# A change to a kernel

A Trainium2 kernel in raw Bass. Each change is traced through the code before it is run; then its result is given, and at the end why.

## The inputs

From the reference program:

~~~python
kernel_name = 'mk_lm_tower_d2_tok_ids512_r4_9d9d85'
~~~

The reference program's inputs, by name, type and shape:

~~~text
x: int32 [8, 256]
L0_tok_embed: float32 [8000, 128]
L0_tok_Wq: float32 [4, 128, 128]
L0_tok_bq: float32 [4, 128]
L0_tok_Wk: float32 [4, 128, 128]
L0_tok_bk: float32 [4, 128]
L0_tok_Wv: float32 [4, 128, 128]
L0_tok_bv: float32 [4, 128]
L0_tok_Wo: float32 [4, 128, 128]
L0_tok_bo: float32 [4, 128]
L0_tok_W1: float32 [4, 128, 512]
L0_tok_b1: float32 [4, 512]
L0_tok_W2: float32 [4, 512, 128]
L0_tok_b2: float32 [4, 128]
L0_tok_g1: float32 [4, 128]
L0_tok_be1: float32 [4, 128]
L0_tok_g2: float32 [4, 128]
L0_tok_be2: float32 [4, 128]
L0_tok_gf: float32 [128]
L0_tok_bf: float32 [128]
L0_attn_norm_gamma: float32 [128]
L0_attn_norm_beta: float32 [128]
L0_attn_w_qkv: float32 [128, 48]
L0_attn_w_out: float32 [16, 128]
L0_attn_b_out: float32 [128]
L0_attn_w_conv: float32 [1, 1, 33, 1]
L0_ffn_pin_w: float32 [256, 128]
L0_ffn_pin_b: float32 [128]
L0_ffn_router_w: float32 [128, 8]
L0_ffn_router_b: float32 [8]
L0_ffn_w1: float32 [8, 128, 512]
L0_ffn_b1: float32 [8, 512]
L0_ffn_w2: float32 [8, 512, 128]
L0_ffn_b2: float32 [8, 128]
L0_ffn_pout_w: float32 [128, 256]
L0_ffn_pout_b: float32 [256]
L0_ffn_ln_g: float32 [128]
L0_ffn_ln_b: float32 [128]
L1_attn_Wq: float32 [8, 128, 128]
L1_attn_bq: float32 [8, 128]
L1_attn_Wk: float32 [8, 128, 128]
L1_attn_bk: float32 [8, 128]
L1_attn_Wv: float32 [8, 128, 128]
L1_attn_bv: float32 [8, 128]
L1_attn_Wo: float32 [1024, 128]
L1_ffn_r_w1: float32 [128, 32]
L1_ffn_r_b1: float32 [32]
L1_ffn_r_w2: float32 [32, 3]
L1_ffn_r_b2: float32 [3]
L1_ffn_wq0: float32 [128, 128]
L1_ffn_wk0: float32 [128, 128]
L1_ffn_wv0: float32 [128, 128]
L1_ffn_wo0: float32 [128, 128]
L1_ffn_wq1: float32 [128, 128]
L1_ffn_wk1: float32 [128, 64]
L1_ffn_wv1: float32 [128, 64]
L1_ffn_wo1: float32 [128, 128]
L1_ffn_wq2: float32 [128, 128]
L1_ffn_wk2: float32 [128, 16]
L1_ffn_wv2: float32 [128, 16]
L1_ffn_wo2: float32 [128, 128]
~~~

## The kernel

This version passes the check below. Parts that the changes do not touch are left out, as marked.

~~~python
from contextlib import ExitStack
import concourse.bass as bass
from concourse import mybir
class Names:
    pass
F32 = mybir.dt.float32
BF16 = mybir.dt.bfloat16
I32 = mybir.dt.int32
ACT = mybir.ActivationFunctionType
ALU = mybir.AluOpType
AX = mybir.AxisListType
P = 128
B, S, D = 8, 256, 128
TOK = B * S
TILES = TOK // P
PAIRS = B // 2
PW = 2 * S
H, DK = 8, 16
SLOT = 32
EPS = 1e-5
# ... lines 21 to 28 left out
        self.eng, self.sem, self.n = eng, sem, 0
# ... lines 30 to 33 left out
    def wait(self, n=None):
        self.eng.wait_ge(self.sem, self.n if n is None else n)
    def step(self, ins):
        self.mark(ins)
        self.wait()
def bank_turns(order, uses):
    turns, n = {}, 0
    for item in order:
        for key in uses(item):
# ... lines 43 to 46 left out
    end, pairs = (B, PAIRS) if last else (3 * B, 3 * PAIRS)
# ... lines 48 to 84 left out
    order = [("A", 0), ("V", 0), ("A", 1), ("V", 1)]
# ... lines 86 to 93 left out
    kind, at = item[0], item[1]
# ... lines 95 to 98 left out
    if kind in ("V", "MT", "T1", "T2", "C1", "C2", "C4", "C5"):
        return [(kind, at)]
    return []
def emit_stages(nc, m, w, sem, ffn, order, out_dram=None):
    turn = bank_turns(order, bank_uses)
    at_turn = {v: k for k, v in turn.items()}
    index, made = {}, {}
    for item in order:
        kind = item[:2] if item[0] == "N" else item[0]
# ... lines 108 to 115 left out
    for item in order:
# ... lines 117 to 122 left out
        if key in turn:
            bank, n = turn[key]
            eng.wait_ge(sem["lin_ready"][bank], n + 1)
    def done(eng, name, key, each=1, more=0):
        if key in index:
            eng.wait_ge(sem[name], each * (index[key] + 1) - more)
    def read_out(key):
        kind, at = key[0], key[1]
# ... lines 131 to 138 left out
        if kind in ("C1", "C4") and ffn:
# ... lines 140 to 143 left out
        bank, n = turn[key]
        if n:
            eng.wait_ge(*read_out(at_turn[(bank, n - 1)]))
    with nc.Block() as block:
# ... lines 148 to 177 left out
                    sp.wait_ge(sem["xT_ready"], index[("C5", at)] + 1)
# ... lines 179 to 396 left out
                                   ).then_inc(sem["xT_ready"], 1)
        @block.vector
        def _(dve):
# ... lines 400 to 432 left out
            for item in order:
# ... lines 434 to 441 left out
                elif kind == "V":
# ... lines 443 to 450 left out
                    src = lin(key)[:, :].rearrange("p (a h d) -> p a h d", a=4, h=H)
# ... lines 452 to 475 left out
                elif kind == "T1":
                    key = ("T1", at)
                    bank_ready(dve, key)
                    src = lin(key)[:, :].rearrange("p (a c) -> p a c", c=SLOT)
# ... lines 480 to 505 left out
        def _(pool):
            chain = Link(pool, sem["pool_chain"])
            for item in order:
                kind, at = item[0], item[1]
                if kind == "A":
# ... lines 511 to 519 left out
                    if ffn:
# ... lines 521 to 523 left out
                        R = m.R[:, 4 * (g % PAIRS):4 * (g % PAIRS) + 4, :]
# ... lines 525 to 534 left out
                elif kind == "N":
                    kind, at = item[1:]
                    R = m.R[:, 4 * (at % PAIRS):4 * (at % PAIRS) + 4, :]
# ... lines 538 to 546 left out
def emit_norms(nc, m, sem, kinds, res=None, final=None, affine=None, turn=True):
# ... lines 548 to 553 left out
    last = kinds[-1]
    stats, mv, vareps, rstd, nmean = m.norm_scratch
    with nc.Block() as block:
# ... lines 557 to 565 left out
        def _(dve):
            chain = Link(dve, sem["dve_chain"])
            def finish(n):
# ... lines 569 to 574 left out
                T, R = group(m.T, g), group(m.R, g)
# ... lines 576 to 579 left out
                    dve.tensor_tensor(R, T, bc4(final[1]), ALU.add).then_inc(sem["h_ready"], 1)
                else:
                    dve.wait_ge(sem["bias_added"], g + 1)
                    dve.tensor_tensor(R, R, T, ALU.add).then_inc(sem["h_ready"], 1)
            for n, (k, g) in enumerate(items):
                if k == "X" and len(kinds) > 1:
                    dve.wait_ge(sem["h_ready"], g + 1)
# ... lines 587 to 602 left out
        def _(pool):
# ... lines 604 to 606 left out
                pool.tensor_tensor(group(m.R, g), group(m.R, g), bc4(final[1]), ALU.add).then_inc(sem["bias_added"], 1)
            for n, (k, g) in enumerate(items):
# ... lines 609 to 616 left out
                if k == last and res is not None and res != "x":
                    R = group(m.R, g)
# ... lines 619 to 625 left out
                    pe.wait_ge(sem["xT_ready"], g - 1)
# ... lines 627 to 630 left out
        def _(act):
# ... lines 632 to 637 left out
                                   ).then_inc(sem["xT_ready"], 1)
                else:
                    act.activation(out, m.bank[g % 2][:, :], ACT.Copy).then_inc(sem["xT_ready"], 1)
            for n, (k, g) in enumerate(items):
                act.wait_ge(sem["rstd_ready"], n + 1)
                if k == "N" and "F" in kinds:
                    act.wait_ge(sem["h_ready"], g + 1)
                for i in range(4):
                    ins = act.activation(group(dest[k], g)[:, i], group(source[k], g)[:, i], ACT.Identity,
                                         scale=rstd[:, n % 3, i:i + 1], bias=nmean[:, n % 3, i:i + 1])
                ins.then_inc(sem["xhat_ready"], 1)
                if turn and k == last and g:
                    turn_out(g - 1)
            if turn:
                turn_out(PAIRS - 1)
# ... lines 653 to 659 stand in the diff
PINV_ITERS = 6
KSIZE = 33
KROW = 32
EXPERTS = 8
FREQ = S // 2 + 1
MT_ = B * P
# ... lines 666 to 702 stand in the diff
    bank, before, last = {}, {}, {}
    start = order.index(("SC",))
    end = max(n for n, item in enumerate(order) if item[0] in INVERSE)
    turn = 0
    for n, item in enumerate(order):
        if item == ("SC",):
# ... lines 709 to 717 stand in the diff
        bank[item], before[item] = turn, last.get(turn)
        last[turn] = item
    return bank, before
def token_mixer(nc, m, t, f, sem, settle, banks, stack):
    def sb(name, shape, dt=F32):
        return stack.enter_context(nc.sbuf_tensor(name, shape, dt))
# ... lines 724 to 740 stand in the diff
    eye = sb("mx_eye", [P, P])
# ... lines 742 to 748 stand in the diff
    blocks = ((0, slice(0, LM)), (1, slice(LM, P)))
    pairof = lambda buf, g: buf[:, 4 * g:4 * g + 4, :]
    flat = lambda x: x.rearrange("p a d -> p (a d)")
    def bank_of(key):
        return banks[:, place[key], :]
    def pinv_bank(kind, hf):
        return banks[:, 2 * hf + (kind in ("B", "ZT")), 0:2 * P].rearrange("p (g n) -> p g n", g=2)
    def read_out(key):
# ... lines 757 to 767 stand in the diff
            for dst, src in ((rows[:, :, :], t.attn_rows.broadcast_to([P, 3, D])), (cols[:, :], t.attn_cols)):
                sp.dma_start(dst, src).then_inc(sem["mix_rows_loaded"], 16)
            for dst, src in ((wqkv[:, :], t.all["L0_attn_w_qkv"]), (wout[:, :], t.all["L0_attn_w_out"])):
                sp.dma_start(dst, src).then_inc(sem["mix_w_loaded"], 16)
# ... lines 772 to 781 left out
        def _(pe):
# ... lines 783 to 791 left out
            for item in order:
                kind, g = item[0], item[-1]
                if kind == "VO":
                    bank = use(item)
                    pe.wait_ge(sem["mix_w_loaded"], 32)
# ... lines 797 to 807 stand in the diff
                    pe.wait_ge(sem["xT_ready"], g + 1)
                    pe.wait_ge(sem["mix_consts"], 3)
                    pe.matmul(bank[0:KROW + DK, :], wqk[:, :], m.xT[:, g * PW:(g + 1) * PW], start=True, stop=True
                              ).then_inc(sem["qk_ready"], 1)
                elif kind == "VW":
                    bank = use(item)
                    pe.wait_ge(sem["vo_copied"], 2)
# ... lines 815 to 817 left out
                    ins.then_inc(sem["vw_ready"], 1)
# ... lines 819 to 825 left out
                elif kind == "S31":
                    bank = use(item)
                    for b2, p in blocks:
                        b = 2 * g + b2
                        pe.matmul(bank[p, 0:S], ql[:, b * LM:(b + 1) * LM], kT[:, b * S:(b + 1) * S], start=True, stop=True)
                    for kt in range(2):
                        for b2 in range(2):
                            b, c = 2 * g + b2, S + (2 * kt + b2) * LM
# ... lines 834 to 840 stand in the diff
                elif kind == "ET":
# ... lines 842 to 850 stand in the diff
                    pe.wait_ge(sem["e_copied"], 2 * g + 1)
                    pe.wait_ge(sem["vw_copied"], g + 1)
                    for b2, p in blocks:
                        for kt in range(2):
                            ins = pe.matmul(bank[p, 0:D], e3T[:, g, kt, p], vw[:, 4 * g + 2 * b2 + kt, :],
                                            start=(kt == 0), stop=(kt == 1))
                    ins.then_inc(sem["p_ready"], 1)
                elif kind == "CV":
                    bank = use(item)
                    pe.wait_ge(sem["mix_toep_loaded"], 16)
                    for b2 in range(2):
                        for qt in range(2):
                            for kt in range(2):
                                c = (2 * b2 + qt) * P
                                ins = pe.matmul(bank[:, c:c + P], toep[:, kt, qt * P:(qt + 1) * P], vw[:, 4 * g + 2 * b2 + kt, :],
                                                start=(kt == 0), stop=(kt == 1))
                    ins.then_inc(sem["conv_ready"], 1)
                elif kind == "SC":
                    for i in range(4):
                        pe.wait_ge(*read_out(before["inverse", i]))
                    pe.wait_ge(sem["a2T_copied"], PAIRS)
                    for hf in range(2):
                        product("A", hf, a2T, a2T).then_inc(sem["a_ready"], 1)
                elif kind == "A":
                    _, it, hf = item
                    pe.wait_ge(sem["z_ready"], 4 * it + 2 * hf - 3)
                    product("A", hf, a2T, z).then_inc(sem["a_ready"], 1)
                elif kind == "B":
                    _, it, hf = item
                    pe.wait_ge(sem["a_copied"], 2 * it + hf + 1)
                    if it:
                        pe.wait_ge(sem["z_ready"], 4 * it + 2 * hf - 2)
                    product("B", hf, a, a).then_inc(sem["b_ready"], 1)
# ... lines 884 to 886 left out
                elif kind == "Z":
                    _, it, hf = item
# ... lines 889 to 896 left out
                    pe.wait_ge(sem["z_ready"], 4 * (PINV_ITERS - 1) + g // 2 + 1)
                    pe.wait_ge(sem["p_copied"], g + 1)
                    pe.matmul(bank[:, 0:D], zT[:, g, :], pv[:, g, :], start=True, stop=True).then_inc(sem["w2_ready"], 1)
                elif kind == "Y":
                    bank = use(item)
                    pe.wait_ge(sem["w2_copied"], g + 1)
                    for qt in range(2):
                        ins = pe.matmul(bank[:, 2 * qt * P:2 * (qt + 1) * P], e1T[:, g, qt, :], w2[:, g, :], start=True, stop=True)
                    ins.then_inc(sem["y_ready"], 1)
                elif kind == "DF":
                    bank = use(item)
                    pe.wait_ge(sem["mix_fwd_loaded"], 16)
                    pe.wait_ge(sem["x_ready"], g // 2 + 1)
                    for kt in range(2):
                        ins = pe.matmul(bank[:, 0:2 * FREQ], X[:, 2 * g + kt, :], fwd[:, kt, :], start=(kt == 0), stop=(kt == 1))
                    ins.then_inc(sem["rf_ready"], 1)
# ... lines 913 to 926 stand in the diff
            act.wait_ge(sem["mix_rows_loaded"], 32)
            for item in order:
                kind, g = item[0], item[-1]
                if kind == "VO":
                    act.wait_ge(sem["vo_turned"], 1)
                    act.activation(wvT[:, :], bank_of(item)[0:DK, 0:P], ACT.Copy).then_inc(sem["vo_copied"], 1)
                    act.wait_ge(sem["vo_turned"], 2)
# ... lines 934 to 952 stand in the diff
                elif kind == "QK":
                    act.wait_ge(sem["qk_ready"], g + 1)
                    act.activation(qT[:, g * PW:(g + 1) * PW], bank_of(item)[0:DK, :], ACT.Copy, scale=DK ** -0.5 / LG
                                   ).then_inc(sem["q_copied"], 1)
                    act.activation(kT[:, g * PW:(g + 1) * PW], bank_of(item)[KROW:KROW + DK, :], ACT.Copy).then_inc(sem["q_copied"], 1)
                elif kind == "VW":
                    act.wait_ge(sem["vw_ready"], g + 1)
# ... lines 960 to 985 stand in the diff
                    act.wait_ge(sem["p_ready"], g + 1)
                    act.wait_ge(sem["all_max"], 2)
                    act.activation(pv[:, g, :], bank_of(item)[:, 0:D], ACT.Copy, scale=sums[:, g, 1:2]
                                   ).then_inc(sem["p_copied"], 1)
                elif kind in ("Z0", "A"):
                    for hf in range(2) if kind == "Z0" else (item[2],):
                        it = 0 if kind == "Z0" else item[1]
                        act.wait_ge(sem["a_ready"], 2 * it + hf + 1)
# ... lines 994 to 997 left out
                elif kind == "B":
                    _, it, hf = item
                    act.wait_ge(sem["g_ready"], 2 * it + hf + 1)
                    act.activation(gg[:, half[hf], :], pinv_bank("G", hf), ACT.Copy).then_inc(sem["g_copied"], 1)
                elif kind == "W2":
                    act.wait_ge(sem["w2_ready"], g + 1)
                    for b2, p in blocks:
                        ins = act.activation(w2[p, g, b2 * D:(b2 + 1) * D], bank_of(item)[p, 0:D], ACT.Copy)
                    ins.then_inc(sem["w2_copied"], 1)
                elif kind == "X":
# ... lines 1008 to 1020 stand in the diff
                    act.activation(f.hT[:, g * S:(g + 1) * S], bank_of(item)[:, 0:S], ACT.Identity, bias=pinb[:, 0:1]
                                   ).then_inc(sem["hT_ready"], 1)
                elif kind == "HN":
                    act.wait_ge(sem["h_psum"], PAIRS + 1)
                    act.activation(f.hT[:, MT_:MTOK], bank_of(item)[:, 0:B], ACT.Identity, bias=pinb[:, 0:1]).then_inc(sem["hT_ready"], 1)
        @block.vector
        def _(dve):
            chain = Link(dve, sem["mix_dve"])
            chain.step(dve.tensor_scalar(eye[:, :], m.ident[:, :], -3.75, None, ALU.mult))
            dve.memset(half8[:, :, :], -0.5)
            dve.memset(wqk[:, DK:KROW], 0.0).then_inc(sem["mix_consts"], 1)
            dve.wait_ge(sem["mix_w_loaded"], 32)
            dve.tensor_copy(wqk[:, 0:DK], wqkv[:, 0:DK])
# ... lines 1034 to 1043 stand in the diff
                h = half[hf]
                if kind == "A":
# ... lines 1046 to 1050 left out
                    dve.scalar_tensor_tensor(out=d[:, h, :], in0=pinv_bank("B", hf), scalar=-0.25, in1=a7[:, h, :], op0=ALU.mult, op1=ALU.add
                                             ).then_inc(sem["d_ready"], 1)
                else:
                    last = it == PINV_ITERS - 1
                    for i, (name, zz) in enumerate((("ZT", zT),) if last else (("Z", z), ("ZT", zT))):
                        dve.wait_ge(sem["zz_ready"], 4 * it + hf + 1 if last else 2 * n + i + 1)
                        dve.scalar_tensor_tensor(out=zz[:, h, :], in0=zz[:, h, :], scalar=3.25, in1=pinv_bank(name, hf),
                                                 op0=ALU.mult, op1=ALU.add).then_inc(sem["z_ready"], 1)
# ... lines 1059 to 1084 stand in the diff
                    for src, dst in ((qT, ql), (kT, kl)):
                        ins = dve.tensor_reduce(dst[:, 2 * g * LM:2 * (g + 1) * LM],
                                                src[:, g * PW:(g + 1) * PW].rearrange("p (n l) -> p n l", l=LG), AX.X, ALU.add)
                    ins.then_inc(sem["landmarks_ready"], 1)
                elif kind == "M2":
                    dve.wait_ge(sem["sim2_ready"], g + 1)
                    chain.step(dve.tensor_reduce(nmax[:, g, 5:6], bank_of(("S2", g))[:, 0:LM], AX.X, ALU.max, negate=True))
                    dve.tensor_scalar(nmax[:, g, 5:6], nmax[:, g, 5:6], 1.0 / LG, None, ALU.mult).then_inc(sem["max2_ready"], 1)
                elif kind == "M31":
# ... lines 1094 to 1096 left out
                    dve.tensor_reduce(nmax[:, g, 1:5], bank[:, S:2 * S].rearrange("p (i l) -> p i l", l=LM), AX.X, ALU.max, negate=True
                                      ).then_inc(sem["max31_ready"], 1)
                elif kind == "A2":
                    dve.wait_ge(sem["exp2_ready"], g + 1)
# ... lines 1101 to 1108 stand in the diff
                    chain.mark(dve.tensor_reduce(rowcol[:, 4 + g:5 + g], a2T[:, g, :], AX.X, ALU.add, apply_absolute_value=True))
                elif kind == "SC":
# ... lines 1111 to 1118 stand in the diff
                    dve.wait_ge(sem["all_max"], 1)
                    chain.step(dve.tensor_tensor(allmax[:, 2:3], allmax[:, 0:1], allmax[:, 1:2], ALU.mult))
# ... lines 1121 to 1128 left out
                elif kind == "CV":
                    dve.wait_ge(sem["bias_added"], g + 1)
                    dve.wait_ge(sem["conv_ready"], g + 1)
                    dve.tensor_tensor(flat(pairof(m.R, g)), flat(pairof(m.R, g)), bank_of(item), ALU.add).then_inc(sem["conv_added"], 1)
                elif kind == "Y":
                    dve.wait_ge(sem["conv_added"], g + 1)
                    dve.wait_ge(sem["y_ready"], g + 1)
                    for i in range(4):
                        b2, qt = i // 2, i % 2
                        R = m.R[:, 4 * g + i, :]
# ... lines 1139 to 1151 stand in the diff
            for buf in (a2, w2):
                ins = pool.memset(buf[:, :, :], 0.0)
            ins.then_inc(sem["mix_consts"], 1)
            pool.memset(f.hT[:, MTOK:], 0.0)
            pool.wait_ge(sem["mix_rows_loaded"], 32)
            for item in order:
# ... lines 1158 to 1176 stand in the diff
                    pool.wait_ge(sem["row_max"], 1)
# ... lines 1178 to 1185 stand in the diff
    settle()
MOE_SEMS = ("logits_ready chosen weights_exp gates_ready gates_turned gates_copied "
# ... lines 1188 to 1190 left out
    def sb(name, shape, dt=F32):
        return stack.enter_context(nc.sbuf_tensor(name, shape, dt))
# ... lines 1193 to 1210 left out
def frequency_experts(nc, m, t, f, sem, settle, banks, stack):
    def sb(name, shape, dt=F32):
        return stack.enter_context(nc.sbuf_tensor(name, shape, dt))
# ... lines 1214 to 1216 left out
    lg, oh1, oh2, key = (sb(n, [P, MTILES, EXPERTS]) for n in ("lg", "oh1", "oh2", "key"))
# ... lines 1218 to 1227 left out
        chain = Link(dve, sem["dve_chain"])
# ... lines 1229 to 1251 left out
        for n, (i0, cn, bank) in enumerate(spare):
# ... lines 1253 to 1256 left out
    def turn_of_experts(even, odd, ahead, first=False):
        with nc.Block() as block:
# ... lines 1259 to 1271 left out
            def _(pe):
# ... lines 1273 to 1286 left out
                def down(j):
                    pe.wait_ge(sem["hid_ready"], 9 * (j + 1))
                    for i in range(MTILES):
# ... lines 1290 to 1292 left out
                        rows = P if i < B else B
# ... lines 1294 to 1323 left out
            def _(act):
                for j in range(2):
                    for c in range(4):
                        for k in range(2):
# ... lines 1328 to 1337 left out
                            act.activation(hid[:, j, c, k * PW:(k + 1) * PW], banks[:, n % 4, :], ACT.Gelu,
                                           bias=b1[:, j, c:c + 1]).then_inc(sem["hid_ready"], 1)
                    n = 9 * j + 8
                    act.wait_ge(sem["up_ready"], n + 1)
                    for c in range(4):
                        ins = act.activation(hid[:, j, c, MT_:MTOK], banks[:, n % 4, c * B:(c + 1) * B], ACT.Gelu,
                                             bias=b1[:, j, c:c + 1])
                    ins.then_inc(sem["hid_ready"], 1)
            @block.vector
            def _(dve):
                if first:
                    route(dve)
                for j in range(2):
                    for i in range(MTILES):
# ... lines 1352 to 1356 left out
                        rows = P if i < B else B
# ... lines 1358 to 1408 left out
    turn = 2 * np.pi * ((s * f) % S) / S
# ... lines 1410 to 1430 left out
    def sb(name, shape, dt=F32):
        return stack.enter_context(nc.sbuf_tensor(name, shape, dt))
# ... lines 1433 to 1437 left out
    nmax, sums, rsum = sb("l1_nmax", [P, 2, 2]), sb("l1_sums", [P, 4, 2]), sb("l1_rsum", [P, 2, 2])
    probs, pT = sb("l1_probs", [P, 3, 2, S]), sb("l1_pT", [P, TR, 2, S])
    scale = float(D) ** -0.5
# ... lines 1441 to 1443 left out
    order = project_items(0)
# ... lines 1445 to 1457 left out
    turn = {key: (n % 2, n // 2) for n, key in enumerate(uses)}
# ... lines 1459 to 1463 left out
                return sem["vo_copied"], 2 * key[1] + 2
# ... lines 1465 to 1474 left out
                        sp.wait_ge(sem["vo_copied"], 2 * j + 2)
# ... lines 1476 to 1509 left out
                                pe.wait_ge(sem["vo_copied"], 2 * j + 2)
# ... lines 1511 to 1556 left out
                        act.activation(vo[:, j, :], lin[:, turn[item][0], 0:D], ACT.Copy).then_inc(sem["vo_copied"], 1)
                        act.activation(bvo[:, j, :], lin[:, turn[item][0], D:2 * D], ACT.Copy).then_inc(sem["vo_copied"], 1)
# ... lines 1559 to 1589 left out
                        dve.wait_ge(sem["vo_copied"], 2 * j + 2)
# ... lines 1591 to 1629 left out
    def sb(name, shape):
        return stack.enter_context(nc.sbuf_tensor(name, shape, F32))
    r.w1, r.b1, r.w2 = sb("r_w1", [P, RH]), sb("r_b1", [RH, 1]), sb("r_w2", [RH, OPTIONS])
    r.rows, r.wall = sb("r_rows", [P, 2, OPTIONS]), sb("wall", [P, OPTIONS, 4 * D])
    r.mean, r.r1 = sb("r_mean", [P, B]), sb("r1", [RH, B])
    r.lg, r.key, r.hot = sb("r_lg", [B, OPTIONS]), sb("r_key", [B, OPTIONS]), sb("r_hot", [B, OPTIONS])
# ... lines 1636 to 1642 left out
    rb1, rw1, rw2, rows, mean, r1 = r.b1, r.w1, r.w2, r.rows, r.mean, r.r1
    lg, key, hot, top, diag, ones, spread = r.lg, r.key, r.hot, r.top, r.diag, r.ones, r.spread
# ... lines 1645 to 1698 left out
def bc4(row):
    return row.unsqueeze(1).broadcast_to([P, 4, D])
def counters(nc, stack, names):
    made = [(n, stack.enter_context(nc.semaphore(n))) for n in names]
    first, last = made[0][1].num, made[-1][1].num
# ... lines 1704 to 1711 left out
        def sb(name, shape, dt=F32):
            return stack.enter_context(nc.sbuf_tensor(name, shape, dt))
        names = list(dict.fromkeys(LAYER_SEMS + NORM_SEMS + MIX_SEMS + MOE_SEMS + WIDE_SEMS + ROUTE_SEMS))
        s, all_sems = counters(nc, stack, names)
        sem = dict(s)
# ... lines 1717 to 1726 left out
        m.ident, m.identb, m.mhalf = sb("ident", [P, P]), sb("identb", [P, P], BF16), sb("mhalf", [P, 4])
        m.R, m.xT = sb("R", [P, TILES, D]), sb("xT", [P, TOK])
        m.rows = sb("rows", [P, 3, D])
# ... lines 1730 to 1732 left out
        m.bank = [banks[:, 0, :], banks[:, 1, :]]
        with ExitStack() as small:
            tok_transformer(nc, m, t, sem, settle, banks, small)
        m.T, m.X = sb("T", [P, TILES, D]), sb("X", [P, TILES, D])
# ... lines 1737 to 1754 left out
        emit_norms(nc, m, sem, ("X",))
# ... lines 1756 to 1764 left out
    def sb(name, shape, dt=F32):
        return stack.enter_context(nc.sbuf_tensor(prefix + name, shape, dt))
# ... lines 1767 to 1776 left out
    m.nmax = sb("nmax", [P, 2, 2, H])
# ... lines 1778 to 1786 left out
    def sb(name, shape, dt=F32):
        return stack.enter_context(nc.sbuf_tensor(name, shape, dt))
# ... lines 1789 to 1793 left out
    m.stats, m.mv = sb("stats", [P, 4, 6]), sb("mv", [P, 2, 4, 2])
# ... lines 1795 to 1844 left out
                    pe.wait_ge(sem["xT_ready"], g - 1)
# ... lines 1846 to 1855 left out
                act.activation(m.xT[:, g * PW:(g + 1) * PW], m.lin[g % 2], ACT.Copy).then_inc(sem["xT_ready"], 1)
# ... lines 1857 to 1942 left out
    t.ids, t.ident, t.positions, t.embed = aps["ids"], aps["ident"], aps["positions"], aps["L0_tok_embed"]
# ... lines 1944 to 1949 left out
~~~

## The check

Each version is built for the chip and then run in the instruction-level simulator with its race detector on. The run must end, and the outputs must be finite and agree with the reference within bounds. A version can fail by a data race, a semaphore race, a deadlock, NaN or inf, wrong values, a read of memory that it has not written, or a refusal by the build. The simulator fills memory that was never written with NaN and refuses most reads of bytes that still belong to an earlier tile. The race detector takes semaphore waits and drains, with what follows from them, as order. Queue order serves between TensorE's matmuls and transposes, except in the row-tile case below; on another engine it does not order a compute instruction's write after an earlier compute instruction's read, whatever the distance. It also counts as data races, when nothing orders them, two engines on one PSUM bank and 32-partition quadrant, reads included; two matmuls from different row tiles of one tiling mode into one bank and quadrant; and two Pool instructions in which different Q7 cores both read or both write the same 16 partitions, the cores being counted from each operand's start partition. A wait on an engine's compute instruction covers its earlier compute instructions. Most reads of SBUF or PSUM bytes last written under another tensor's name are refused, padding included.

## Change 1, to the kernel above

~~~diff
--- before.py
+++ after.py
@@ -653,7 +653,7 @@
 MIX_SEMS = ("mix_rows_loaded mix_w_loaded mix_toep_loaded mix_fwd_loaded mix_pin_loaded experts_ahead mix_consts f_stats f_rstd f_xhat h_ready x_stats x_rstd n_ready n_turned xT_ready "
             "bias_added qk_ready q_copied vw_ready vw_copied vo_turned vo_copied landmarks_ready sim2_ready max2_ready exp2_ready a2_ready a2_turned a2T_copied "
             "sim31_ready max31_ready exp31_ready e_turned e_copied p_ready p_copied conv_ready conv_added row_max all_max scaled aa_ready a_ready a_copied b_ready g_ready d_ready g_copied "
-            "zz_ready z_ready w2_ready w2_copied y_ready y_added r_stats r_rstd x_ready x_added rf_ready rf_copied h_psum hT_ready "
+            "zz_ready z_ready w2_ready w2_copied y_ready y_added r_stats r_rstd x_ready x_added rf_ready rf_act rf_dve h_psum hT_ready "
             "mix_dve mix_pool").split()
 LM = 64
 LG = S // LM
@@ -666,37 +666,21 @@
 MTOK = MT_ + B
 MTILES = B + 1
 def mixer_order():
-    order = [("VO",), ("F", 0)]
-    for s in range(PAIRS):
-        if s + 1 < PAIRS:
-            order.append(("F", s + 1))
-        if s >= 1:
-            order += [("M2", s - 1), ("E2", s - 1), ("M31", s - 1)]
-        order += [("H", s)]
-        if s >= 1:
-            order += [("A2", s - 1), ("E31", s - 1)]
-        order += [("N", s)]
-        if s >= 2:
-            order += [("ET", s - 2)]
-        order += [("QK", s), ("VW", s), ("L", s), ("S2", s), ("S31", s)]
-    g = PAIRS - 1
-    order += [("M2", g), ("E2", g), ("A2", g), ("SC",), ("M31", g), ("E31", g), ("ET", g - 1), ("Z0",)]
-    shadow = [[("P", 0), ("CV", 0)], [("ET", g), ("P", 1)], [("CV", 1), ("P", 2)], [("CV", 2)], [("P", 3)], [("CV", 3)]]
+    order = [("VO",)] + [("F", g) for g in range(PAIRS)]
+    order += [("H", 0), ("H", 1), ("N", 0), ("NT", 0), ("H", 2), ("N", 1), ("QK", 0), ("VW", 0), ("NT", 1), ("H", 3), ("N", 2), ("N", 3),
+              ("L", 0), ("CV", 0), ("QK", 1), ("NT", 2), ("NT", 3), ("S2", 0), ("L", 1), ("M2", 0), ("E2", 0), ("VW", 1),
+              ("QK", 2), ("QK", 3), ("A2", 0), ("S2", 1), ("L", 2), ("M2", 1), ("AT", 0), ("E2", 1), ("S31", 0), ("S2", 2), ("L", 3),
+              ("A2", 1), ("M2", 2), ("E2", 2), ("S31", 1), ("S2", 3), ("M31", 0), ("E31", 0), ("AT", 1), ("M2", 3), ("E2", 3),
+              ("A2", 2), ("AT", 2), ("S31", 2), ("M31", 1), ("A2", 3), ("AT", 3), ("E31", 1), ("M31", 2), ("SC",), ("ET", 0), ("S31", 3),
+              ("E31", 2), ("M31", 3), ("VW", 2), ("CV", 1), ("E31", 3), ("VW", 3), ("ET", 1), ("P", 0), ("Z0",)]
+    shadow = [[("P", 1), ("ET", 2)], [("P", 2), ("ET", 3)], [("P", 3)], [("CV", 2)], [("CV", 3)], []]
     for it in range(PINV_ITERS):
-        last = it == PINV_ITERS - 1
         if it:
             order += [("A", it, 0), ("A", it, 1)]
         order += [("B", it, 0), ("B", it, 1)] + shadow[it][:1] + [("Z", it, 0), ("Z", it, 1)] + shadow[it][1:]
-    order += [("W2", 0), ("W2", 1)]
-    for g in range(PAIRS):
-        order += [("Y", g)]
-        if g + 2 < PAIRS:
-            order += [("W2", g + 2)]
-        order += [("R", g)]
-        if g:
-            order += [("X", g - 1), ("DF", 2 * g - 2), ("DF", 2 * g - 1), ("HP", g - 1)]
-    g = PAIRS - 1
-    order += [("X", g), ("DF", 2 * g), ("DF", 2 * g + 1), ("HP", g), ("HN",)]
+    order += [("W2", g) for g in range(PAIRS)] + [("Y", g) for g in range(PAIRS)]
+    order += [("R", 0), ("R", 1), ("X", 0), ("R", 2), ("X", 1), ("DF", 0), ("DF", 1), ("R", 3), ("DF", 2), ("DF", 3), ("X", 2),
+              ("HP", 0), ("HP", 1), ("X", 3), ("DF", 4), ("DF", 5), ("DF", 6), ("HP", 2), ("DF", 7), ("HP", 3), ("HN",)]
     return order
 INVERSE = ("SC", "A", "B", "Z")
 def mixer_places(order):
@@ -709,9 +693,9 @@
             for i in range(4):
                 before["inverse", i] = last.get(i)
                 last[i] = ("inverse", i)
-        if item[0] not in ("VO", "N", "QK", "VW", "S2", "A2", "S31", "ET", "P", "CV", "W2", "Y", "DF", "HP", "HN"):
+        if item[0] not in ("VO", "NT", "QK", "VW", "S2", "AT", "S31", "ET", "P", "CV", "W2", "Y", "DF", "HP", "HN"):
             continue
-        free = range(4, 8) if start < n < end else range(8)
+        free = range(4, 8) if start < n < end or item[0] in ("S31", "ET", "P", "CV") else range(4) if n < start else range(8)
         turn = (turn + 1) % 8
         while turn not in free:
             turn = (turn + 1) % 8
@@ -724,17 +708,17 @@
     rows, cols, wqkv = sb("mx_rows", [P, 3, D]), sb("mx_cols", [P, 2]), sb("mx_wqkv", [P, 3 * DK])
     wqk = sb("mx_wqk", [P, KROW + DK])
     wout, wvT, vo = sb("mx_wout", [DK, D]), sb("mx_wvT", [DK, P]), sb("mx_vo", [P, D])
-    T, X = sb("mx_T", [P, 2, 4, D]), m.X
-    fstats, fmv, fve = sb("f_stats", [P, 4, 6]), sb("f_mv", [P, 2, 4, 2]), sb("f_ve", [P, 2, 4])
-    frs, fnb = sb("f_rs", [P, 2, 4]), sb("f_nb", [P, 2, 4])
-    xstats, xmv, xve = sb("x_stats", [P, 4, 6]), sb("x_mv", [P, 2, 4, 2]), sb("x_ve", [P, 2, 2, 4])
-    xrs, xnb = sb("x_rs", [P, 2, 2, 4]), sb("x_nb", [P, 2, 2, 4])
-    xs1 = sb("x_s1", [P, 2, 4])
+    T, X = sb("mx_T", [P, PAIRS, 4, D]), m.X
+    fstats, fmv, fve = sb("f_stats", [P, 2, 4, 6]), sb("f_mv", [P, PAIRS, 4, 2]), sb("f_ve", [P, PAIRS, 4])
+    frs, fnb = sb("f_rs", [P, PAIRS, 4]), sb("f_nb", [P, PAIRS, 4])
+    xstats, xmv, xve = sb("x_stats", [P, 2, 4, 6]), sb("x_mv", [P, PAIRS, 4, 2]), sb("x_ve", [P, PAIRS, 2, 4])
+    xrs, xnb = sb("x_rs", [P, PAIRS, 2, 4]), sb("x_nb", [P, PAIRS, 2, 4])
+    xs1 = sb("x_s1", [P, PAIRS, 4])
     half8 = sb("mx_half", [P, 2, 4])
     qT, kT = sb("mx_q", [DK, TOK]), sb("mx_k", [DK, TOK])
     ql, kl = sb("mx_ql", [DK, B * LM]), sb("mx_kl", [DK, B * LM])
     vw = sb("mx_vw", [P, TILES, D])
-    e1, e3, e2 = sb("mx_e1", [P, 2, 2, 2, LM]), sb("mx_e3", [P, 2, S]), sb("mx_e2", [P, 2, LM])
+    e1, e3, e2 = sb("mx_e1", [P, PAIRS, 2, 2, LM]), sb("mx_e3", [P, PAIRS, S]), sb("mx_e2", [P, PAIRS, LM])
     nmax, sums = sb("mx_nmax", [P, PAIRS, 6]), sb("mx_sums", [P, PAIRS, 6])
     e1T, e3T = sb("mx_e1T", [P, PAIRS, 2, P]), sb("mx_e3T", [P, PAIRS, 2, P])
     a2, a2T, z, zT, a, a7, d, gg = (sb("mx_" + n, [P, PAIRS, P]) for n in ("a2", "a2T", "z", "zT", "a", "a7", "d", "g"))
@@ -742,7 +726,7 @@
     rowcol, allmax = sb("mx_rowcol", [P, 10]), sb("mx_allmax", [P, 6])
     pv, w2 = sb("mx_pv", [P, PAIRS, D]), sb("mx_w2", [P, PAIRS, 2 * D])
     toep, fwd, pin, pinb = sb("mx_toep", [P, 2, S]), sb("mx_fwd", [P, 2, 2 * FREQ]), sb("mx_pin", [P, 2, P]), sb("mx_pinb", [P, 1])
-    xf = sb("mx_xf", [P, 2, MTOK])
+    xf = sb("mx_xf", [P, B, 2, FREQ])
     order = mixer_order()
     place, before = mixer_places(order)
     half = [slice(0, 2), slice(2, 4)]
@@ -757,11 +741,15 @@
         kind, g = key[0], key[-1]
         if kind == "inverse":
             return sem["z_ready"], 4 * (PINV_ITERS - 1) + g // 2 + 1
-        name, each = {"VO": ("vo_copied", 1), "N": ("xT_ready", 1), "QK": ("q_copied", 2), "VW": ("vw_copied", 1), "S2": ("exp2_ready", 1),
-                      "A2": ("a2T_copied", 1), "S31": ("exp31_ready", 1), "ET": ("e_copied", 2), "P": ("p_copied", 1),
-                      "CV": ("conv_added", 1), "W2": ("w2_copied", 1), "Y": ("y_added", 1), "DF": ("rf_copied", 1),
+        if kind == "VO":
+            return sem["vo_copied"], 2
+        if kind == "DF":
+            return sem["rf_dve" if g % 2 else "rf_act"], g // 2 + 1
+        name, each = {"NT": ("xT_ready", 1), "QK": ("q_copied", 2), "VW": ("vw_copied", 1), "S2": ("exp2_ready", 1),
+                      "AT": ("a2T_copied", 1), "S31": ("exp31_ready", 1), "ET": ("e_copied", 2), "P": ("p_copied", 1),
+                      "CV": ("conv_added", 1), "W2": ("w2_copied", 1), "Y": ("y_added", 1),
                       "HP": ("hT_ready", 1)}[kind]
-        return sem[name], (2 if kind == "VO" else each * (g + 1))
+        return sem[name], each * (g + 1)
     with nc.Block() as block:
         @block.sync
         def _(sp):
@@ -797,11 +785,11 @@
                     pe.transpose(bank[0:DK, 0:P], wqkv[:, 2 * DK:3 * DK], m.ident[:, :]).then_inc(sem["vo_turned"], 1)
                     pe.wait_ge(sem["vo_copied"], 1)
                     pe.matmul(bank[:, P:2 * P], wvT[:, :], wout[:, :], start=True, stop=True).then_inc(sem["vo_turned"], 1)
-                elif kind == "N":
+                elif kind == "NT":
                     bank = use(item)
                     pe.wait_ge(sem["n_ready"], g + 1)
                     for i in range(4):
-                        ins = pe.transpose(bank[:, i * P:(i + 1) * P], T[:, g % 2, i], m.ident[:, :])
+                        ins = pe.transpose(bank[:, i * P:(i + 1) * P], T[:, g, i], m.ident[:, :])
                     ins.then_inc(sem["n_turned"], 1)
                 elif kind == "QK":
                     bank = use(item)
@@ -834,7 +822,7 @@
                             ins = pe.matmul(bank[:, c:c + LM], qT[:, b * S + kt * P:b * S + (kt + 1) * P],
                                             kl[:, b * LM:(b + 1) * LM], start=True, stop=True)
                     ins.then_inc(sem["sim31_ready"], 1)
-                elif kind == "A2":
+                elif kind == "AT":
                     bank = use(item)
                     pe.wait_ge(sem["a2_ready"], g + 1)
                     pe.transpose(bank[:, 0:P], a2[:, g, :], m.ident[:, :]).then_inc(sem["a2_turned"], 1)
@@ -842,9 +830,9 @@
                     bank = use(item)
                     pe.wait_ge(sem["exp31_ready"], g + 1)
                     for kt in range(2):
-                        pe.transpose(bank[:, kt * P:(kt + 1) * P], e3[:, g % 2, kt * P:(kt + 1) * P], m.ident[:, :])
+                        pe.transpose(bank[:, kt * P:(kt + 1) * P], e3[:, g, kt * P:(kt + 1) * P], m.ident[:, :])
                     for kt in range(2):
-                        ins = pe.transpose(bank[:, (2 + kt) * P:(3 + kt) * P], e1[:, g % 2, kt].rearrange("p b l -> p (b l)"), m.ident[:, :])
+                        ins = pe.transpose(bank[:, (2 + kt) * P:(3 + kt) * P], e1[:, g, kt].rearrange("p b l -> p (b l)"), m.ident[:, :])
                     ins.then_inc(sem["e_turned"], 1)
                 elif kind == "P":
                     bank = use(item)
@@ -913,14 +901,15 @@
                 elif kind == "HP":
                     bank = use(item)
                     pe.wait_ge(sem["mix_pin_loaded"], 48)
-                    pe.wait_ge(sem["rf_copied"], 2 * g + 2)
+                    pe.wait_ge(sem["rf_act"], g + 1)
+                    pe.wait_ge(sem["rf_dve"], g + 1)
                     for r in range(2):
-                        ins = pe.matmul(bank[:, 0:S], pin[:, r, :], xf[:, r, g * S:(g + 1) * S], start=(r == 0), stop=(r == 1))
+                        ins = pe.matmul(bank[:, 0:S].rearrange("p (b f) -> p b f", b=2), pin[:, r, :], xf[:, 2 * g:2 * g + 2, r, 0:P], start=(r == 0), stop=(r == 1))
                     ins.then_inc(sem["h_psum"], 1)
                 elif kind == "HN":
                     bank = use(item)
                     for r in range(2):
-                        ins = pe.matmul(bank[:, 0:B], pin[:, r, :], xf[:, r, MT_:MTOK], start=(r == 0), stop=(r == 1))
+                        ins = pe.matmul(bank[:, 0:B], pin[:, r, :], xf[:, :, r, P], start=(r == 0), stop=(r == 1))
                     ins.then_inc(sem["h_psum"], 1)
         @block.scalar
         def _(act):
@@ -934,19 +923,18 @@
                     act.activation(vo[:, :], bank_of(item)[:, P:2 * P], ACT.Copy).then_inc(sem["vo_copied"], 1)
                 elif kind == "F":
                     act.wait_ge(sem["f_rstd"], g + 1)
-                    if g >= 2:
-                        act.wait_ge(sem["n_turned"], g - 1)
                     for i in range(4):
-                        ins = act.activation(T[:, g % 2, i], m.R[:, 4 * g + i, :], ACT.Identity,
-                                             scale=frs[:, g % 2, i:i + 1], bias=fnb[:, g % 2, i:i + 1])
+                        ins = act.activation(T[:, g, i], m.R[:, 4 * g + i, :], ACT.Identity,
+                                             scale=frs[:, g, i:i + 1], bias=fnb[:, g, i:i + 1])
                     ins.then_inc(sem["f_xhat"], 1)
                 elif kind == "N":
                     act.wait_ge(sem["x_rstd"], g + 1)
                     act.wait_ge(sem["h_ready"], g + 1)
                     for i in range(4):
-                        ins = act.activation(T[:, g % 2, i], m.R[:, 4 * g + i, :], ACT.Identity,
-                                             scale=xrs[:, g % 2, 1, i:i + 1], bias=xnb[:, g % 2, 1, i:i + 1])
+                        ins = act.activation(T[:, g, i], m.R[:, 4 * g + i, :], ACT.Identity,
+                                             scale=xrs[:, g, 1, i:i + 1], bias=xnb[:, g, 1, i:i + 1])
                     ins.then_inc(sem["n_ready"], 1)
+                elif kind == "NT":
                     act.wait_ge(sem["n_turned"], g + 1)
                     act.activation(m.xT[:, g * PW:(g + 1) * PW], bank_of(item), ACT.Identity, scale=cols[:, 0:1], bias=cols[:, 1:2]
                                    ).then_inc(sem["xT_ready"], 1)
@@ -960,26 +948,24 @@
                     act.activation(flat(pairof(vw, g)), bank_of(item), ACT.Copy).then_inc(sem["vw_copied"], 1)
                 elif kind == "E2":
                     act.wait_ge(sem["max2_ready"], g + 1)
-                    if g >= 2:
-                        act.wait_ge(sem["a2_ready"], g - 1)
-                    act.activation(e2[:, g % 2, :], bank_of(("S2", g))[:, 0:LM], ACT.Exp, bias=nmax[:, g, 5:6], scale=1.0 / LG,
+                    act.activation(e2[:, g, :], bank_of(("S2", g))[:, 0:LM], ACT.Exp, bias=nmax[:, g, 5:6], scale=1.0 / LG,
                                    accum_out=sums[:, g, 0:1]).then_inc(sem["exp2_ready"], 1)
                 elif kind == "E31":
                     act.wait_ge(sem["max31_ready"], g + 1)
                     bank = bank_of(("S31", g))
-                    if g >= 2:
-                        act.wait_ge(sem["e_turned"], g - 1)
-                    act.activation(e3[:, g % 2, :], bank[:, 0:S], ACT.Exp, bias=nmax[:, g, 0:1], accum_out=sums[:, g, 1:2])
+                    act.activation(e3[:, g, :], bank[:, 0:S], ACT.Exp, bias=nmax[:, g, 0:1], accum_out=sums[:, g, 1:2])
                     for i in range(4):
-                        ins = act.activation(e1[:, g % 2, i // 2, i % 2, :], bank[:, S + i * LM:S + (i + 1) * LM], ACT.Exp,
+                        ins = act.activation(e1[:, g, i // 2, i % 2, :], bank[:, S + i * LM:S + (i + 1) * LM], ACT.Exp,
                                              bias=nmax[:, g, 1 + i:2 + i], accum_out=sums[:, g, 2 + i:3 + i])
                     ins.then_inc(sem["exp31_ready"], 1)
-                elif kind == "A2":
+                elif kind == "AT":
                     act.wait_ge(sem["a2_turned"], g + 1)
                     act.activation(a2T[:, g, :], bank_of(item)[:, 0:P], ACT.Copy).then_inc(sem["a2T_copied"], 1)
                 elif kind == "ET":
                     act.wait_ge(sem["e_turned"], g + 1)
                     bank = bank_of(item)
+                    if g >= 2:
+                        act.wait_ge(sem["p_ready"], g - 1)
                     act.activation(e3T[:, g].rearrange("p k n -> p (k n)"), bank[:, 0:2 * P], ACT.Copy).then_inc(sem["e_copied"], 1)
                     act.activation(e1T[:, g].rearrange("p k n -> p (k n)"), bank[:, 2 * P:4 * P], ACT.Copy).then_inc(sem["e_copied"], 1)
                 elif kind == "P":
@@ -1008,13 +994,12 @@
                     act.wait_ge(sem["r_rstd"], g + 1)
                     for i in range(4):
                         ins = act.activation(X[:, 4 * g + i, :], m.R[:, 4 * g + i, :], ACT.Identity,
-                                             scale=frs[:, g % 2, i:i + 1], bias=fnb[:, g % 2, i:i + 1])
+                                             scale=frs[:, g, i:i + 1], bias=fnb[:, g, i:i + 1])
                     ins.then_inc(sem["x_ready"], 1)
-                elif kind == "DF":
+                elif kind == "DF" and g % 2 == 0:
                     act.wait_ge(sem["rf_ready"], g + 1)
-                    src = bank_of(item)[:, 0:2 * FREQ].rearrange("p (r f) -> p r f", r=2)
-                    act.activation(xf[:, :, g * P:(g + 1) * P], src[:, :, 0:P], ACT.Copy)
-                    act.activation(xf[:, :, MT_ + g:MT_ + g + 1], src[:, :, P:P + 1], ACT.Copy).then_inc(sem["rf_copied"], 1)
+                    act.activation(xf[:, g].rearrange("p r f -> p (r f)"), bank_of(item)[:, 0:2 * FREQ], ACT.Copy
+                                   ).then_inc(sem["rf_act"], 1)
                 elif kind == "HP":
                     act.wait_ge(sem["mix_pin_loaded"], 48)
                     act.wait_ge(sem["h_psum"], g + 1)
@@ -1034,10 +1019,10 @@
             dve.tensor_copy(wqk[:, KROW:KROW + DK], wqkv[:, DK:2 * DK]).then_inc(sem["mix_consts"], 1)
             def statistics(stats, mv, g):
                 for i in range(4):
-                    ins = dve.bn_stats(stats[:, i, :], m.R[:, 4 * g + i, :])
+                    ins = dve.bn_stats(stats[:, g % 2, i, :], m.R[:, 4 * g + i, :])
                 chain.step(ins)
                 for i in range(4):
-                    ins = dve.bn_aggr(mv[:, g % 2, i, :], stats[:, i, :])
+                    ins = dve.bn_aggr(mv[:, g, i, :], stats[:, g % 2, i, :])
                 chain.step(ins)
             def inner(it, hf, kind):
                 n = 2 * it + hf
@@ -1059,26 +1044,21 @@
             for item in order:
                 kind, g = item[0], item[-1]
                 if kind == "F":
-                    if g >= 2:
-                        dve.wait_ge(sem["f_xhat"], g - 1)
                     statistics(fstats, fmv, g)
-                    dve.tensor_scalar(fve[:, g % 2, :], fmv[:, g % 2, :, 1], EPS, None, ALU.add)
-                    dve.tensor_scalar(fnb[:, g % 2, :], fmv[:, g % 2, :, 0], -1.0, None, ALU.mult).then_inc(sem["f_stats"], 1)
+                    dve.tensor_scalar(fve[:, g, :], fmv[:, g, :, 1], EPS, None, ALU.add)
+                    dve.tensor_scalar(fnb[:, g, :], fmv[:, g, :, 0], -1.0, None, ALU.mult).then_inc(sem["f_stats"], 1)
                 elif kind == "H":
                     dve.wait_ge(sem["f_xhat"], g + 1)
                     if g == 0:
                         dve.wait_ge(sem["mix_rows_loaded"], 32)
-                    chain.step(dve.tensor_tensor(T[:, g % 2], T[:, g % 2], bc4(rows[:, 0, :]), ALU.mult))
-                    dve.tensor_tensor(pairof(m.R, g), T[:, g % 2], bc4(rows[:, 1, :]), ALU.add).then_inc(sem["h_ready"], 1)
+                    chain.step(dve.tensor_tensor(T[:, g], T[:, g], bc4(rows[:, 0, :]), ALU.mult))
+                    dve.tensor_tensor(pairof(m.R, g), T[:, g], bc4(rows[:, 1, :]), ALU.add).then_inc(sem["h_ready"], 1)
                     dve.wait_ge(sem["h_ready"], g + 1)
-                    if g >= 2:
-                        dve.wait_ge(sem["bias_added"], g - 1)
-                        dve.wait_ge(sem["n_ready"], g - 1)
                     statistics(xstats, xmv, g)
-                    dve.tensor_scalar(xve[:, g % 2, 0, :], xmv[:, g % 2, :, 1], EPS, None, ALU.add)
-                    dve.tensor_scalar(xve[:, g % 2, 1, :], xmv[:, g % 2, :, 1], 1.0 + EPS, EPS * EPS, ALU.mult, ALU.add)
+                    dve.tensor_scalar(xve[:, g, 0, :], xmv[:, g, :, 1], EPS, None, ALU.add)
+                    dve.tensor_scalar(xve[:, g, 1, :], xmv[:, g, :, 1], 1.0 + EPS, EPS * EPS, ALU.mult, ALU.add)
                     for i in range(2):
-                        ins = dve.tensor_scalar(xnb[:, g % 2, i, :], xmv[:, g % 2, :, 0], -1.0, None, ALU.mult)
+                        ins = dve.tensor_scalar(xnb[:, g, i, :], xmv[:, g, :, 0], -1.0, None, ALU.mult)
                     ins.then_inc(sem["x_stats"], 1)
                 elif kind == "L":
                     dve.wait_ge(sem["q_copied"], 2 * g + 2)
@@ -1101,8 +1081,9 @@
                     chain.step(dve.reciprocal(sums[:, g, 0:1], sums[:, g, 0:1]))
                     dve.wait_ge(sem["mix_consts"], 3)
                     for b2, p in blocks:
-                        ins = dve.tensor_scalar(a2[p, g, p], e2[p, g % 2, :], sums[p, g, 0:1], None, ALU.mult)
+                        ins = dve.tensor_scalar(a2[p, g, p], e2[p, g, :], sums[p, g, 0:1], None, ALU.mult)
                     ins.then_inc(sem["a2_ready"], 1)
+                elif kind == "AT":
                     dve.wait_ge(sem["a2_ready"], g + 1)
                     dve.tensor_reduce(rowcol[:, g:g + 1], a2[:, g, :], AX.X, ALU.add, apply_absolute_value=True)
                     dve.wait_ge(sem["a2T_copied"], g + 1)
@@ -1111,8 +1092,6 @@
                     chain.wait()
                     dve.tensor_reduce(rowcol[:, 8:10], rowcol[:, 0:8].rearrange("p (a b) -> p a b", a=2), AX.X, ALU.max
                                       ).then_inc(sem["row_max"], 1)
-                elif kind == "E31":
-                    pass
                 elif kind == "Z0":
                     dve.wait_ge(sem["exp31_ready"], PAIRS)
                     chain.step(dve.reciprocal(sums[:, :, 1:6], sums[:, :, 1:6]))
@@ -1139,13 +1118,14 @@
                         ins = dve.scalar_tensor_tensor(out=R, in0=bank_of(item)[:, (2 * qt + b2) * P:(2 * qt + b2 + 1) * P],
                                                        scalar=sums[:, g, 2 + 2 * qt + b2:3 + 2 * qt + b2], in1=R, op0=ALU.mult, op1=ALU.add)
                     ins.then_inc(sem["y_added"], 1)
+                elif kind == "DF" and g % 2:
+                    dve.wait_ge(sem["rf_ready"], g + 1)
+                    dve.tensor_copy(xf[:, g].rearrange("p r f -> p (r f)"), bank_of(item)[:, 0:2 * FREQ]).then_inc(sem["rf_dve"], 1)
                 elif kind == "R":
                     dve.wait_ge(sem["y_added"], g + 1)
-                    if g >= 2:
-                        dve.wait_ge(sem["x_ready"], g - 1)
                     statistics(fstats, fmv, g)
-                    dve.tensor_scalar(fve[:, g % 2, :], fmv[:, g % 2, :, 1], EPS, None, ALU.add)
-                    dve.tensor_scalar(fnb[:, g % 2, :], fmv[:, g % 2, :, 0], -1.0, None, ALU.mult).then_inc(sem["r_stats"], 1)
+                    dve.tensor_scalar(fve[:, g, :], fmv[:, g, :, 1], EPS, None, ALU.add)
+                    dve.tensor_scalar(fnb[:, g, :], fmv[:, g, :, 0], -1.0, None, ALU.mult).then_inc(sem["r_stats"], 1)
         @block.gpsimd
         def _(pool):
             chain = Link(pool, sem["mix_pool"])
@@ -1158,19 +1138,19 @@
                 kind, g = item[0], item[-1]
                 if kind == "F":
                     pool.wait_ge(sem["f_stats"], g + 1)
-                    chain.step(pool.tensor_tensor(frs[:, g % 2, :], fve[:, g % 2, :], half8[:, 0, :], ALU.pow))
-                    pool.tensor_tensor(fnb[:, g % 2, :], fnb[:, g % 2, :], frs[:, g % 2, :], ALU.mult).then_inc(sem["f_rstd"], 1)
+                    chain.step(pool.tensor_tensor(frs[:, g, :], fve[:, g, :], half8[:, 0, :], ALU.pow))
+                    pool.tensor_tensor(fnb[:, g, :], fnb[:, g, :], frs[:, g, :], ALU.mult).then_inc(sem["f_rstd"], 1)
                 elif kind == "H":
                     pool.wait_ge(sem["x_stats"], g + 1)
-                    chain.step(pool.tensor_tensor(xrs[:, g % 2], xve[:, g % 2], half8[:, :, :], ALU.pow))
-                    pool.tensor_tensor(xnb[:, g % 2], xnb[:, g % 2], xrs[:, g % 2], ALU.mult).then_inc(sem["x_rstd"], 1)
-                    chain.step(pool.tensor_scalar(xs1[:, g % 2, :], xrs[:, g % 2, 0, :], 1.0, None, ALU.add))
+                    chain.step(pool.tensor_tensor(xrs[:, g], xve[:, g], half8[:, :, :], ALU.pow))
+                    pool.tensor_tensor(xnb[:, g], xnb[:, g], xrs[:, g], ALU.mult).then_inc(sem["x_rstd"], 1)
+                    chain.step(pool.tensor_scalar(xs1[:, g, :], xrs[:, g, 0, :], 1.0, None, ALU.add))
                 elif kind == "N":
                     pool.wait_ge(sem["x_rstd"], g + 1)
                     pool.wait_ge(sem["n_ready"], g + 1)
                     for i in range(4):
                         R = m.R[:, 4 * g + i, :]
-                        ins = pool.tensor_scalar(R, R, xs1[:, g % 2, i:i + 1], xnb[:, g % 2, 0, i:i + 1], ALU.mult, ALU.add)
+                        ins = pool.tensor_scalar(R, R, xs1[:, g, i:i + 1], xnb[:, g, 0, i:i + 1], ALU.mult, ALU.add)
                     chain.step(ins)
                     pool.tensor_tensor(pairof(m.R, g), pairof(m.R, g), bc4(rows[:, 2, :]), ALU.add).then_inc(sem["bias_added"], 1)
                 elif kind == "SC":
@@ -1178,8 +1158,8 @@
                     pool.partition_all_reduce(allmax[:, 0:2], rowcol[:, 8:10], P, bass.bass_isa.ReduceOp.max).then_inc(sem["all_max"], 1)
                 elif kind == "R":
                     pool.wait_ge(sem["r_stats"], g + 1)
-                    chain.step(pool.tensor_tensor(frs[:, g % 2, :], fve[:, g % 2, :], half8[:, 0, :], ALU.pow))
-                    pool.tensor_tensor(fnb[:, g % 2, :], fnb[:, g % 2, :], frs[:, g % 2, :], ALU.mult).then_inc(sem["r_rstd"], 1)
+                    chain.step(pool.tensor_tensor(frs[:, g, :], fve[:, g, :], half8[:, 0, :], ALU.pow))
+                    pool.tensor_tensor(fnb[:, g, :], fnb[:, g, :], frs[:, g, :], ALU.mult).then_inc(sem["r_rstd"], 1)
                 elif kind == "X":
                     pool.wait_ge(sem["x_ready"], g + 1)
                     pool.tensor_tensor(pairof(m.R, g), pairof(m.R, g), pairof(X, g), ALU.add)
~~~

### Trace

1. The diff, hunk by hunk.
- `MIX_SEMS`: `rf_copied` becomes `rf_act` and `rf_dve`.
- `mixer_order`: new fixed order, with new items `NT` and `AT`.
- `mixer_places`: banks go to `NT`, `AT`; `S31`, `ET`, `P`, `CV` get banks 4-7, other items before `SC` banks 0-3.
- Buffers: `T`, the statistics other than `fstats` and `xstats` (two slots), `e1`, `e2`, `e3` grow to `PAIRS` = 4 slots; `xf` becomes `[P, B, 2, FREQ]`.
- `read_out`: new names, `DF` split by parity.
- PE: `NT`, `AT`, index `g`; `HP` and `HN` read the new `xf`.
- ScalarE: three waits removed, `NT` split off, `p_ready` wait added in `ET`, even `DF` only.
- VectorE: four waits removed, `stats` slot `g % 2`, `AT` split off, odd `DF` copy.
- Pool: index `g`.

2. Banks, running `turn` from 0. VO 1, NT0 2, QK0 3, VW0 0, NT1 1, CV0 4, QK1 0, NT2 1, NT3 2, S2(0) 3, VW1 0, QK2 1, QK3 2, S2(1) 3, AT0 0, S31(0) 4, S2(2) 0, S31(1) 5?: after turn 0 the search gives 4, so S31(1) has bank 4. Then S2(3) 0, AT1 1, AT2 2, S31(2) 4, AT3 0. At `SC` the last users are AT3, AT1, AT2, S2(1). After it: ET0 4, S31(3) 5, VW2 6, CV1 7, VW3 4, ET1 5, P0 6, P1 7, ET2 4, P2 5, ET3 6, P3 7, CV2 4, CV3 5.

3. Does a reused bank wait on something later in a queue? The body of `use` is left out; its counts come from `read_out(before[item])`.
- S31(0) needs `conv_added` 1: VectorE CV0 needs `bias_added` 1 from Pool N0, all earlier.
- S31(1) needs `exp31_ready` 1, although E31(0) stands later in `order`. E31(0) needs M31(0) on VectorE. VectorE items ahead of it are L3, A2(1), M2(2); ScalarE has E2(2). These need only S2(2), QK3 and earlier PE items, issued before S31(1). PE stalls, then goes on.
- S2(2) on bank 0 needs `a2T_copied` 1; ScalarE AT0 precedes E2(1) and is free.
- S31(2) needs E31(1). ScalarE ahead of it: AT1, E2(3), AT2, AT3. ScalarE AT3 waits `a2_turned` 4, which PE gives in AT3, and PE issues AT3 after S31(2) in `("S31", 2), ("M31", 1), ("A2", 3), ("AT", 3), ("E31", 1)`. With S31(1) and S31(2) both on bank 4 this would be a cycle, so the placement needs a recheck.

4. Recheck of `turn`, with `turn = (turn + 1) % 8` and the `while`. AT0 leaves turn 0. S31(0): 1, 2, 3 rejected, bank 4. S2(2): 5, 6, 7 rejected, bank 0. S31(1): from 0, bank 4. S2(3): bank 0. AT1: 1. AT2: 2. S31(2): 3 is rejected, bank 4, and `last.get(4)` is `("S31", 1)`. `E31`, `M31`, `M2`, `E2`, `A2` take no bank, so they do not move `turn`. The earlier part holds too: CV0 on 4 sends QK1 to 0, and S2(1) on 3 sends AT0 through 4-7 to 0. Every item of the upper group that follows an item of the lower group lands on bank 4.

5. The cycle with numbers.
- PE, S31(2): `bank = use(item)`, with `read_out(("S31", 1))` = `exp31_ready`, 1 × (1 + 1) = 2.
- `exp31_ready` reaches 2 only at the end of ScalarE E31(1): `ins.then_inc(sem["exp31_ready"], 1)`.
- ScalarE's stream has AT3 before E31(1): `act.wait_ge(sem["a2_turned"], g + 1)` = 4. The Trainium skill, "PSUM — Partial Sum Buffer", states that the ScalarE queue is strict FIFO, so E31(1) cannot pass this wait.
- `a2_turned` stands at 3 after AT0, AT1, AT2. The fourth increment is PE's `pe.transpose(bank[:, 0:P], a2[:, g, :], ...).then_inc(sem["a2_turned"], 1)` in AT3, behind the blocked S31(2).
- PE waits for ScalarE and ScalarE for PE. No other line increments either semaphore.
The one unseen link is that `use` waits on `read_out(before[item])`. The printed `read_out` has an entry for every bank kind but `HN`, the last item, and the printed branches such as `S31` carry no other bank wait. Without such a wait S31(2) would overwrite bank 4 under M31(1) and E31(1) reads.

6. Is anything met before the cycle? `T[:, g]`: F writes, VectorE H waits `f_xhat` g+1 and rewrites, ScalarE N waits `h_ready` g+1, PE NT waits `n_ready` g+1. Each slot is used by one `g`, so the removed `n_turned` wait guards nothing now.

7. `stats[:, g % 2]`: `chain.step` follows both the `bn_stats` and the `bn_aggr` group, so reuse at g+2 is ordered. The removed VectorE waits (`f_xhat`, `bias_added`, `n_ready`, `x_ready`) guarded slot reuse of `fnb`, `xnb`, `xve`, which the four slots remove. `R` rewrites `fnb[:, g]` long after F's read, through `y_added`.

8. `m.xT`: ScalarE NT g writes after `n_turned` g+1; QK g waits `xT_ready` g+1. Some lines of VW are left out, but VW g follows QK g on PE. Bank 1 at NT1 waits `vo_copied` 2, NT2 waits `xT_ready` 2, QK2 waits `xT_ready` 3: all given by earlier ScalarE items.

9. Bank conflicts between readers before the cycle. S2(g): VectorE M2 reads, ScalarE E2 waits `max2_ready` g+1. S31(0): E31 waits `max31_ready` 1, incremented by the last M31 reduce. S2(3) on bank 0 waits `exp2_ready` 3, which covers both readers of S2(2). `e2[:, g]`, `e3[:, g]`, `e1[:, g]` are written once each, so their removed waits leave no gap.

10. VectorE AT g: waits `a2_ready` g+1 before reading `a2`, then `a2T_copied` g+1. For g = 3 it stalls on `a2T_copied` 4 as part of the same hang.

11. Space: `T` grows by 4096 bytes a partition, `e1` and `e3` by 2048 each, `e2` by 512, the statistics by under 1 KiB. `xf` was 2 × 1032 floats and is 8 × 2 × 129 = 2064 floats, the same. The total cannot be formed from the printed lines. One more semaphore is added.

12. Places past the hang. `act.wait_ge(sem["p_ready"], g - 1)`: ET2 needs P0, ET3 needs P1, both earlier. P0's ScalarE copy waits `all_max` 2 yet stands before `Z0`; the line giving the second increment is left out, and VectorE Z0 needs only `exp31_ready` 4, which is earlier. `HP` g waits `rf_act` and `rf_dve` g+1, covering DF 2g and 2g+1; its operand `xf[:, 2g:2g+2, r, 0:P]` gives 256 columns, matching the output. `HN` follows HP3, which waited 4 and 4. The VectorE copy from PSUM to SBUF in fp32 is legal.

13. Weighing. No race or unwritten read turns up in the items ahead of S31(2). The cycle of step 5 holds on every schedule: PE stops at `exp31_ready` 2, ScalarE at `a2_turned` 4. A refusal for space is possible but not shown by the printed lines. The forecast is a deadlock at S31(2).

Verdict before the run: it deadlocks (chance of passing: 4 in 100).

### Result

The version failed with a data race.

~~~text
RaceCondition: Single-core race (core 0)
WRITE(mx_vw) without proper synchronization with prior op READ(mx_vw) which is PE instruction #2434, but this WRITE is only synchronized with PE instructions through #2427.
Prior Instruction I-4325 :  PE Matmult out=[dt.float32@banks_set+2176:[[4096, 128], [1, 128]]] in=[dt.float32@mx_vw_set:[[2048, 128], [1, 128]], dt.float32@mx_toep_set+128:[[512, 128], [1, 128]]] start_tensor_calc=True stop_tensor_calc=False tile_size=(128, 128) tile_position=(0, 0) 
Current Instruction I-4831 : ACT Activation wait:S[vw_ready]>=1 out=[dt.float32@mx_vw_set:[[2048, 128], [1, 512]]] in=[dt.float32@banks_set:[[4096, 128], [1, 512]], 0, 1, 0] func=ActivationFunctionType.Copy  update:S[vw_copied]++1
~~~

## Trying a fix

PE #2434 (I-4325) reads `vw`; I-4831, ScalarE's VW 0 copy, writes it knowing PE only through #2427. After #2427, NT 1 gives #2428 to #2431 and CV 0 begins at #2432. #2434 is its third matmul: `toep` offset 128, bank offset 2176 = 4 x 512 + 128. CV has no `vw_copied` wait; the old order put P 0, which has one, ahead. The new order moved CV 0 forward. CV needs its own `vw_copied` g + 1 wait, which also protects CV 1.

The new order also has step 5's cycle, and ET 0 would likewise await E31 2 through bank 4. The single `turn` skips 5 to 7. Choosing the least recently used allowed bank gives CV 0 and S31 0 to 2 banks 4 to 7.

~~~diff
--- before.py
+++ after.py
@@ -688,5 +688,5 @@
     start = order.index(("SC",))
     end = max(n for n, item in enumerate(order) if item[0] in INVERSE)
-    turn = 0
+    used = [-1] * 8
     for n, item in enumerate(order):
         if item == ("SC",):
@@ -694,10 +694,10 @@
                 before["inverse", i] = last.get(i)
                 last[i] = ("inverse", i)
+                used[i] = n
         if item[0] not in ("VO", "NT", "QK", "VW", "S2", "AT", "S31", "ET", "P", "CV", "W2", "Y", "DF", "HP", "HN"):
             continue
         free = range(4, 8) if start < n < end or item[0] in ("S31", "ET", "P", "CV") else range(4) if n < start else range(8)
-        turn = (turn + 1) % 8
-        while turn not in free:
-            turn = (turn + 1) % 8
+        turn = min(free, key=lambda i: used[i])
+        used[turn] = n
         bank[item], before[item] = turn, last.get(turn)
         last[turn] = item
@@ -846,4 +846,5 @@
                 elif kind == "CV":
                     bank = use(item)
+                    pe.wait_ge(sem["vw_copied"], g + 1)
                     pe.wait_ge(sem["mix_toep_loaded"], 16)
                     for b2 in range(2):
~~~

Every CV follows its VW copy, and ScalarE reaches VW 0 without CV 0. ET 0 now takes bank 4 after CV 0, S31 3 bank 5 after E31 0, VW 2 bank 6 after E31 1, and CV 1 bank 7 after E31 2, all reachable. W2 takes banks 0 to 3 after the inverse. No space is added. The risk is a left-out wait, above all around `all_max` and `Z0`, or a further race beyond the first message. Chance of passing: 80 in 100.

The patched version passed the check.

The run confirms that the patched program has neither the race nor a deadlock; it was not run on a chip. The new wait cures the race; the overlap of CV 0 with ScalarE's VW 0 copy that it ends was the fault itself. No run tested the bank hunk alone, and its cycle rests on the left-out `use`. "The single `turn` skips 5 to 7" holds only ahead of `SC`: S31 3 had bank 5.

## Why change 1 failed

The rule, from the check: semaphore waits and drains, with what follows from them, are the order between two engines. Before the change each CV g followed P g on PE, and P's `pe.wait_ge(sem["vw_copied"], g + 1)` protected the read. The Trainium skill, "Trainium Architecture — The Big Picture", says engines synchronize only through semaphores, so a chip could convolve stale `vw` too (not run).

The trace in hindsight. Step 13 is false: "No race or unwritten read turns up in the items ahead of S31(2)." No step visited PE's side of CV0. Step 2 placed it on bank 4, and step 3 followed only its VectorE side: "VectorE CV0 needs `bias_added` 1 from Pool N0, all earlier". Steps 6 to 10 checked other buffers and never named `vw`. The unedited `CV` branch was taken as safe after its move. PE's first `vw_copied` wait, likely QK1's on bank 0, comes after CV0.

Step 12 also slips, with no bearing on the race: "VectorE Z0 needs only `exp31_ready` 4" omits the printed `dve.wait_ge(sem["all_max"], 1)` in that branch, which Pool's `SC` item satisfies earlier in the order.

The bank table of steps 2 and 4, the cycle counts of step 5 and the sizes of step 11 recount correctly. The race ended the first run before the cycle could show. The patched version places S31(2) on bank 7, unused until then, so its pass does not show whether the cycle was real.

To carry over. When a change reorders items that carry hand-written waits, list for every moved item, edited or not, each buffer it reads or writes and what orders that access against the conflicting accesses. An item moved ahead of a neighbour on its own engine loses the waits it had been inheriting from that neighbour, unless something else still gives the same order.
